# A change to a kernel

A Trainium2 kernel in raw Bass for eight cores. Each change is traced through the code before it is run; then its result is given, and at the end why.

## The inputs

The reference program's inputs, by name, type and shape, before any split over the cores:

~~~text
L0_attn_x: float32 [4, 4096, 1024]
L0_attn_qW: float32 [4, 256, 256]
L0_attn_qb: float32 [4, 256]
L0_attn_kW: float32 [4, 256, 256]
L0_attn_kb: float32 [4, 256]
L0_attn_vW: float32 [4, 256, 256]
L0_attn_vb: float32 [4, 256]
L0_attn_oW: float32 [4, 256, 256]
L0_attn_ob: float32 [4, 256]
L0_attn_J: float32 [1024]
L0_ffn_weight: float32 [1024, 1024]
L0_ffn_bias: float32 [1024]
L1_attn_Wq: float32 [1024, 1024]
L1_attn_bq: float32 [1024]
L1_attn_Wk: float32 [1024, 128]
L1_attn_bk: float32 [128]
L1_attn_Wv: float32 [1024, 128]
L1_attn_bv: float32 [128]
L1_attn_Wo: float32 [1024, 1024]
L1_attn_bo: float32 [1024]
L1_ffn_W_r: float32 [1024, 1024]
L1_ffn_W_k: float32 [1024, 1024]
L1_ffn_W_v: float32 [1024, 1024]
L1_ffn_mu_r: float32 [1024]
L1_ffn_mu_k: float32 [1024]
~~~

## The kernel

This version passes the check below. Parts that the changes do not touch are left out, as marked.

~~~python
import numpy as np
import ml_dtypes
import contextlib
import concourse.bass as bass
import concourse.mybir as mybir
from concourse.bass_utils import run_bass_kernel_spmd
F32 = mybir.dt.float32
BF16 = mybir.dt.bfloat16
F32R = mybir.dt.float32r
I32 = mybir.dt.int32
AF = mybir.ActivationFunctionType
ALU = mybir.AluOpType
AX = mybir.AxisListType
MAGIC = float(np.float32(1.5 * 2 ** 23))
D = 1024
SEQ = 4096
SPAN = 2176
NSL = SPAN // 128
QUAT_TAB = {
# ... lines 20 to 23 left out
}
BIAS_SGN = np.array([[1, -1, -1, -1], [1, 1, 1, -1], [1, -1, 1, 1], [1, 1, -1, 1]],
                    np.float32)
TILES = [(2048, 128), (0, 512), (512, 512), (1024, 512), (1536, 512)]
NT = len(TILES)
STEPS = [(T, c, s) for T, (a, w) in enumerate(TILES) for c in range(8) for s in range(32 * w // 512)]
NST = len(STEPS)
# ... lines 31 to 43 stand in the diff
    plan = {e: {} for e in ("pe", "dve", "act", "pool", "sp")}
    def put(e, it, *what):
        plan[e].setdefault(it, []).append(what)
    def chunk(T, j, o, z, b):
        put("pool", o, "xb", T, j)
        for i in range(8):
            put("pe", o + 2 * i, "o", T, j, i)
# ... lines 51 to 57 stand in the diff
        for i, f in enumerate((16, 18, 22, 24, 28, 30, 34, 36)):
            put("pe", b + f, "f", T, j, i)
        put("dve", b + 38, "z2", T, j)
# ... lines 61 to 81 stand in the diff
            chunk(T - 1, j, B + (12, 30, 50, 76)[j], B + (28, 46, 71, 92)[j], B + 108 + 32 * j)
            put("sp", B + 156 + 32 * j, "xld", T, j)
        put("sp", B + 92, "wld", T - 1, "f")
        put("sp", B + 241, "wld", T, "o")
    L = NT - 1
    B = BASE[L]
    put("pool", B + 100, "w1qkv")
    put("sp", B + 220, "x2", 4)
    for i in range(2):
        put("sp", B + 230, "x2", i)
    E = NST + 8
    put("sp", E, "wld", L, "f")
    put("sp", E + 1, "x2", 2)
# ... lines 95 to 97 left out
    def prep(i, at):
        for n, e in enumerate(at):
            put("pe", e, "pre", *i, n)
            put("dve" if n == 1 else "act", e + 0.5, "prev", *i, n)
    def last(j, o, z1, n1, q, z2, n2):
        put("pool", NST - 8 + 2 * j, "xb", L, j)
        for i in range(8):
            put("pe", o + 0.1 * i, "o", L, j, i)
# ... lines 106 to 112 stand in the diff
        for i in range(8):
            put("pe", q + 10.4 + 0.1 * i, "f", L, j, i)
        put("dve", z2, "z2", L, j)
        put("act", z2 + 3, "r2", L, j)
        put("dve", n2, "n2", L, j)
        put("sp", n2, "y2", L, j)
    last(0, E + 5, E + 8.6, E + 15.2, E + 24.2, E + 42.4, E + 54)
# ... lines 120 to 126 left out
    for j in range(4):
        e = E + 80 + 5 * j
        put("pe", e, "yt", L, j)
        put("act", e + 0.4, "yte", L, j)
        prep((3, j), [e + 0.5 + 0.45 * n for n in range(10)])
    for e in plan:
        plan[e] = {it: plan[e][it] for it in sorted(plan[e])}
# ... lines 134 to 160 left out
class Counts:
# ... lines 162 to 164 left out
    def handle(self, sem):
        if sem not in self.handles:
            self.handles[sem] = self.stack.enter_context(self.nc.semaphore("S_" + sem))
            self.n[sem] = 0
        return self.handles[sem]
    def up(self, sem, *key, by=1):
        h = self.handle(sem)
        self.n[sem] += by
        self.value[(sem,) + key] = self.n[sem]
        return h, by
    def at(self, sem, *key):
        if self.known and (sem,) + key not in self.known:
            raise KeyError((sem,) + key)
        return self.handle(sem), self.known.get((sem,) + key, 1)
def build_program(known):
    nc = bass.Bass("TRN2", target_bir_lowering=False)
    def din(name, shape, dt=F32):
        return nc.dram_tensor(name, shape, dt, kind="ExternalInput").ap()
    XF = din("XF", [D, SEQ])
    XST = din("XST", [SPAN, D])
    QW = din("QW", [4, 256, 256]); QB4 = din("QB4", [128, 8])
# ... lines 186 to 189 left out
    FW = din("FW", [D, D]); FB = din("FB", [1, D])
# ... lines 191 to 198 left out
    QD = nc.dram_tensor("QD", [8, 128, SPAN], BF16, kind="Internal").ap()
    WOD = nc.dram_tensor("WOD", [128, 8 * D], BF16, kind="Internal").ap()
    FWD = nc.dram_tensor("FWD", [128, 8 * D], BF16, kind="Internal").ap()
    OBD = nc.dram_tensor("OBD", [1, D], F32, kind="Internal").ap()
# ... lines 203 to 205 left out
    with (
        nc.sbuf_tensor("TY2", [128, 18496], F32) as TY2t,
        nc.sbuf_tensor("TY3", [128, 18944], F32) as TY3t,
        nc.sbuf_tensor("TE", [128, 20480], BF16) as TEt,
        nc.sbuf_tensor("TX", [128, 5120], F32) as TXt,
        nc.sbuf_tensor("BIASB", [128, 64], F32) as BIASB_t,
        nc.sbuf_tensor("SMALL", [128, 192], F32) as SMALL_t,
        nc.sbuf_tensor("IDB", [128, 128], BF16) as IDB_t,
        nc.psum_tensor("PALL", [128, 4096], F32) as PALL_t,
        stack,
        nc.Block() as block,
    ):
        C = Counts(nc, stack, known)
        up, at = C.up, C.at
        TY2 = TY2t.ap(); TY3 = TY3t.ap(); TE = TEt.ap(); TX = TXt.ap()
        BIASB = BIASB_t.ap(); SMALL = SMALL_t.ap(); PALL = PALL_t.ap(); IDB = IDB_t.ap()
        def bview(t, byte_off, cols):
            return t.bitcast(BF16)[:, byte_off // 2:byte_off // 2 + cols]
        def fview(t, byte_off, cols):
            return t.bitcast(F32)[:, byte_off // 4:byte_off // 4 + cols]
        def PB(b, a, n, dt=None):
            if dt is not None:
                return PALL.bitcast(dt)[:, 1024 * b + a: 1024 * b + a + n]
            return PALL[:, 512 * b + a: 512 * b + a + n]
# ... lines 230 to 235 left out
        def KTB(sgn, w, ih, half):
            a = (0 if sgn > 0 else 2048) + (w * 2 + ih) * 256 + half * 128
            return bview(TE, 24576, 4096)[:, a:a + 128]
        def QTB(sgn, w, ih, half):
            a = (0 if sgn > 0 else 2048) + (w * 2 + ih) * 256 + half * 128
            return bview(TE, 32768, 4096)[:, a:a + 128]
        VWB = bview(TE, 0, 8 * D)
        VPOS = bview(TY2, 61440, 2048)
        OPOS = bview(TY2, 57344, 2048)
        def OSTG(comp):
            return bview(TY2, 40960 + comp * 4096, 2048)
        VBST = fview(TY2, 36864, 1024)
        OBST = fview(TY2, 32768, 1024)
        OBROW = fview(TY2, 28672, 1024)
        def XA(p, c, a, n):
            if p == 0:
                return bview(TE, 16384, 4096)[:, c * 512 + a:c * 512 + a + n]
            return bview(TY3, 65536, 4096)[:, c * 512 + a:c * 512 + a + n]
        def SQ(h, j, n):
            return TX[:, h * 2048 + j * 512:h * 2048 + j * 512 + n]
        VBB = TX[:, 4096:5120]
        ONEF = TX[:, 0:128]
# ... lines 258 to 263 stand in the diff
        def QB(c, a, n, p0=0, np_=128):
            return TE[p0:p0 + np_, 16384 + c * 512 + a:16384 + c * 512 + a + n]
        def Z(j):
            return TX[:, (j % 4) * 1024:(j % 4 + 1) * 1024]
        FBB = TX[:, 4096:5120]
        def ATT(T, c):
            k = (8 * T + c - 8) % 10 * 512 if T else 4096 + 128 * c
            return bview(TY3, 65536, 5120)[:, k:k + TILES[T][1]]
        TQ = fview(TY2, 65792, 512)
        MQ = fview(TY2, 67840, 512)
        XD = bview(TY2, 69888, 1024)
        XDT = bview(TY2, 71936, 1024)
        def Y2O(T, j):
            return XD if T < NT - 1 else bview(TY2, 51200 + 2048 * j, 1024)
        def TEV(T):
            return "teva" if T == NT - 1 else "tev"
        FWB = bview(TY2, 34816, 8 * D)
        def WFF(T):
            return WB if T < NT - 1 else FWB
# ... lines 283 to 312 left out
        B1BB, EX, RL, DF, MF = (fview(TX, 4096 * k, D) for k in range(5))
        XK, SG, KA, AT1 = (bview(TY2, 65792 + 2048 * k, D) for k in range(4))
# ... lines 315 to 319 left out
            return bview(TY3, 71712 + 128 * hh, 512).rearrange("p (x c) -> p x c", c=256)[64 * hh:64 * hh + 64, :, 0:64]
        MU = fview(TY3, 72480, 16)
        def DEN(t, a, n):
            return SMALL[:, (t % 2) * 16 + a:(t % 2) * 16 + a + n]
        def NEGM(t, a, n):
            return SMALL[:, 32 + (t % 2) * 16 + a:32 + (t % 2) * 16 + a + n]
        UNITS = a_units()
# ... lines 327 to 332 stand in the diff
        pbank = {w: n % 4 for n, w in enumerate(PREP)}
        def part_of(i, j):
            return (0, TILES[q_tile(i)][1]) if j < 0 else (128 * j, 128)
        def readout(w):
            return ("yte",) + w[:2] if w[2] == "yt" else ("prevv" if w[2] == 1 else "prev",) + w
        CP = c_plan()
        tbank = {w: n % 2 for n, w in enumerate(w for w in CP["pe"] if w[0] in ("tp", "at", "xt"))}
        LASTB = (NT - 1, TILES[-1][1] // 128 - 1)
        def prev_chunk(T, j):
            if T == "w":
                return ("w", j - 1) if j else None
            if j:
                return (T, j - 1)
            return (T - 1, TILES[T - 1][1] // 128 - 1) if T else ("w", 7)
        @block.sync
        def _(y):
            y.dma_start(out=SMALL[:, 0:8], in_=JV).then_inc(*up("jload", by=16))
            y.dma_start(out=SMALL[:, 8:16], in_=KB4).then_inc(*up("kb4", by=16))
            y.dma_start(out=VBST, in_=VBI.broadcast_to([128, D])).then_inc(*up("vbst", by=16))
            y.dma_start(out=SMALL[:, 16:24], in_=QB4).then_inc(*up("qb4", by=16))
            y.dma_start(out=OBST, in_=OBI.broadcast_to([128, D])).then_inc(*up("obst", by=16))
            for comp in range(4):
                y.wait_ge(*at("ostg", comp))
# ... lines 356 to 397 stand in the diff
                        else:
                            y.wait_ge(*(at("omm", T, TILES[T][1] // 128 - 1, 1) if T < NT - 1 else at("pv", NST - 1)))
                            y.dma_start(out=WFF(T), in_=FWD).then_inc(*up("wld", T, which, by=16))
                    elif name == "xld":
                        T, j = k
# ... lines 403 to 409 stand in the diff
                        T, j = k
                        r0 = TILES[T][0] + 128 * j
                        y.wait_ge(*at("n2", T, j))
                        y.dma_start(out=Y2SP[r0:r0 + 128, :], in_=Y2O(T, j)).then_inc(*up("y2sp", T, j, by=16))
                    elif name == "x2":
                        i, = k
                        a, w = TILES[q_tile(i)]
                        y.wait_ge(*at("y2sp", q_tile(i), w // 128 - 1))
                        y.wait_ge(*at("sc", BASE[4] + (4 + i if i < 4 else 3) * SPP[4] - 1))
                        y.dma_start_transpose((bview(TY3, 24576 + 8192 * i, 4096) if i < 4 else XLAST
                                               ).rearrange("p (c n) -> p c n", n=w), Y2SP[a:a + w, :]
                                              ).then_inc(*up("x2_%d" % i, by=16))
            for n in range(NST):
                beside(n)
                T, c, s = STEPS[n]
                if s == SPP[T] - 1 and T + 1 < NT:
                    y.wait_ge(*at("sc", n))
                    q_load(T + 1, c)
            for it in BP["sp"]:
                if it >= NST:
                    beside(it)
            y.wait_ge(*at("y2sp", *LASTB))
            y.dma_start(out=B1BB, in_=B1O.broadcast_to([128, D])).then_inc(*up("b1o", by=16))
            y.dma_start(out=BAND, in_=BANDM).then_inc(*up("band", by=16))
            y.dma_start(out=MU[:, 0:8], in_=MUR).then_inc(*up("mu", by=16))
            y.dma_start(out=MU[:, 8:16], in_=MUK).then_inc(*up("mu", by=16))
            for name, t in CP["sp"]:
                y.wait_ge(*at("n4", t))
                y.dma_start(out=YOUT[128 * t:128 * t + 128, :], in_=Z4(t)).then_inc(*up("yout%d" % (t % 2), t, by=16))
            y.wait_ge(*at("yout0", NSL - 1))
            y.wait_ge(*at("yout1", NSL - 2))
        @block.gpsimd
        def _(g):
            def table(dst, W_ap, sem):
                g.dma_start(out=dst.rearrange("p (w h c) -> p w h c", h=2, c=256),
                            in_=W_ap.rearrange("w (h p) c -> p w h c", p=128)).then_inc(*up(sem, by=16))
            def x_load(i):
                src = XF[:, 512 * i:512 * i + 512].rearrange("(c p) n -> p c n", p=128)
# ... lines 448 to 454 stand in the diff
            table(bview(TE, 24576, 2048), KW, "kpos")
            x_load(0)
            table(VPOS, VW, "vpos")
            table(bview(TE, 32768, 2048), QW, "qpos")
            x_load(1)
            table(OPOS, OW, "opos")
            g.dma_start(out=IDB, in_=IDENT).then_inc(*up("idb", by=16))
            g.wait_ge(*at("obst"))
            for w in range(4):
                for ob in range(4):
                    d_, s_ = OBROW[0:1, ob * 256:(ob + 1) * 256], OBST[0:1, w * 256:(w + 1) * 256]
                    sgn = float(BIAS_SGN[ob, w])
                    if w == 0:
                        op = g.tensor_scalar(d_, s_, sgn, None, ALU.mult)
                    else:
                        if ob == 0:
                            g.wait_ge(*at("obw", w - 1))
                        op = g.tensor_tensor(d_, d_, s_, ALU.add if sgn > 0 else ALU.subtract)
                op.then_inc(*(up("obw", w) if w < 3 else up("obrow")))
            for i in range(2, 8):
                x_load(i)
            def weight(dst, W_ap, sem):
                g.dma_start(out=dst.rearrange("p (c n) -> p c n", c=8), in_=W_ap.rearrange("(c p) n -> p c n", p=128)
# ... lines 478 to 484 stand in the diff
                        g.tensor_tensor(Z(j), Z(j), OBB, ALU.add).then_inc(*up("xb", T, j))
                    elif name == "xf":
                        T, j = k
                        g.wait_ge(*at("fbb"))
                        g.wait_ge(*at("quant", T, j))
                        g.tensor_tensor(Z(j), Z(j), FBB, ALU.add).then_inc(*up("xf", T, j))
                    elif name == "w1qkv":
                        g.wait_ge(*at("sc", BASE[4] + 2 * SPP[4] - 1))
                        weight(W1QB, W1Q, "w1q")
                        g.wait_ge(*at("sc", BASE[4] + 3 * SPP[4] - 1))
                        weight(W1KB, W1K, "w1k")
                        weight(W1VB, W1V, "w1v")
                        g.dma_start(out=B1VB, in_=B1V.broadcast_to([128, 128])).then_inc(*up("b1v", by=16))
                    elif name == "w1o":
                        g.wait_ge(*at("omm", NT - 1, 3, 1))
                        weight(W1OB, W1O, "w1o")
                    elif name == "wk":
                        g.wait_ge(*at("pv", NST - 1))
                        g.wait_ge(*at("xb", NT - 1, 3))
                        weight(WKB, WKT, "wk")
                    else:
                        g.wait_ge(*at("fmm", NT - 1, 3, 1))
# ... lines 507 to 509 left out
            g.wait_ge(*at("y2sp", *LASTB))
# ... lines 511 to 513 left out
            for name, t, *k in CP["pool"]:
                if name == "resl":
# ... lines 516 to 519 left out
                    g.dma_start(out=Z3(t), in_=Y2SP[128 * t:128 * t + 128, :]).then_inc(*up("resl%d" % (t % 2), t, by=16))
                elif name == "res":
                    g.wait_ge(*at("b1o"))
                    g.wait_ge(*at("resl%d" % (t % 2), t))
                    g.tensor_tensor(Z3(t), Z3(t), B1BB, ALU.add).then_inc(*up("res", t))
# ... lines 525 to 547 left out
                elif name == "sq":
# ... lines 549 to 554 left out
                    g.tensor_tensor(KA[:, 512 * nh:512 * nh + 512], rl, rl, ALU.mult).then_inc(*up("sq2", t, nh))
                else:
                    g.wait_ge(*at("u", t, 0))
                    g.wait_ge(*at("u", t, 1))
                    g.tensor_tensor(Z4(t), Z4(t), X3(t), ALU.add).then_inc(*up("z4", t))
        @block.scalar
        def _(s):
            s.wait_ge(*at("jred"))
            s.activation(SMALL[:, 32:40], SMALL[:, 24:32], AF.Sin, accum_out=SMALL[:, 40:41]).then_inc(*up("sin"))
            for u, (kind, i, h) in enumerate(UNITS):
# ... lines 565 to 568 left out
                for j in range(4):
                    oc = h + 2 * j
                    s.wait_ge(*at("amm", u, j))
                    if j == 0:
                        s.wait_ge(*at("bias"))
                        if u >= 2:
                            before = [w for w in range(u) if UNITS[w][0] != "v" and UNITS[w][2] == h][-1]
                            s.wait_ge(*at("aev", before, 3))
                    s.activation(SQ(h, j, n), PB(4 * (u % 2) + j, 0, n), AF.Square,
                                 bias=BIASB[:, col + oc:col + oc + 1]).then_inc(*up("sq", u, j))
                s.wait_ge(*at("ssum", u))
                s.activation(SQ(h, 0, n), SQ(h, 0, n), AF.Ln, bias=1e-6).then_inc(*up("sqln", u))
                s.wait_ge(*at("sqln", u))
                s.activation(SQ(h, 0, n), SQ(h, 0, n), AF.Exp, scale=-0.5).then_inc(*up("rn", u))
            def rstd_b(name, T, j):
                base = 96 + 16 * j if name == "r1" else 160
                var = SMALL[:, base + 13:base + 14]
                s.wait_ge(*at(name + "v", T, j))
                s.activation(var, var, AF.Ln, bias=1e-5).then_inc(*up(name + "ln", T, j))
                s.wait_ge(*at(name + "ln", T, j))
# ... lines 589 to 594 stand in the diff
                    if name == "tev":
                        s.wait_ge(*at("tmm", T, j))
                        s.wait_ge(*at("fmm", *prev_chunk(T, j), 1))
                        s.activation(XDT, PB(4, 0, 1024, BF16), AF.Copy).then_inc(*up("teva", T, j))
                        continue
                    if name == "yte":
                        s.wait_ge(*at("yt", T, j))
# ... lines 602 to 605 left out
                        continue
# ... lines 607 to 613 left out
                    else:
                        dst, col = Q1(oc - 2, a, w), 30 + oc
                        if (T, j, oc) == PREP[2]:
                            s.wait_ge(*at("pvf", NT - 1, 7))
# ... lines 618 to 620 left out
            s.activation(ECOL, BIASB[:, 63:64], AF.Exp).then_inc(*up("ec"))
# ... lines 622 to 631 left out
            s.wait_ge(*at("y2sp", *LASTB))
            for name, t, *k in CP["act"]:
                if name == "ex":
                    p, = k
                    s.wait_ge(*at("mx", t, p))
                    for hh in (0, 1):
# ... lines 638 to 640 left out
                        op = s.activation(PX(t, p)[:, hh * 384:hh * 384 + 384], PB(2 * (p % 2) + hh, 0, 384), AF.Exp,
                                          bias=NEGM(t, c, 1), scale=1.0, accum_out=DEN(t, 8 * hh + p, 1))
# ... lines 643 to 670 left out
                elif name == "sg1":
                    s.wait_ge(*at("sga", t, 0))
                    s.wait_ge(*at("sga", t, 1))
                    s.activation(EX, EX, AF.Ln, bias=1.0).then_inc(*up("sg1", t))
                elif name == "sg2":
# ... lines 676 to 679 left out
                    s.activation(SG, EX, AF.Exp, scale=-1.0).then_inc(*up("sg2", t))
# ... lines 681 to 686 left out
                else:
# ... lines 688 to 690 left out
                    s.activation(var, var, AF.Ln, bias=1e-5).then_inc(*up(name + "ln", t))
                    s.wait_ge(*at(name + "ln", t))
                    s.activation(var, var, AF.Exp, scale=-0.5).then_inc(*up(name, t))
        @block.vector
        def _(v):
            def chain(op):
                op.then_inc(*up("dv", C.n.get("dv", 0)))
                v.wait_ge(C.handle("dv"), C.n["dv"])
# ... lines 699 to 706 left out
            v.tensor_scalar(bview(TE, 28672, 2048), bview(TE, 24576, 2048), -1.0, None, ALU.mult).then_inc(*up("kneg"))
            def bias_cols(col, src):
                for w in range(4):
                    for ob in range(4):
                        d_ = BIASB[:, col + 2 * ob:col + 2 * ob + 2]
                        s_ = SMALL[:, src + 2 * w:src + 2 * w + 2]
                        sgn = float(BIAS_SGN[ob, w])
# ... lines 714 to 723 left out
            bias_cols(0, 16).then_inc(*up("bias"))
            v.wait_ge(*at("vbst"))
            for w in range(4):
                for ob in range(4):
                    d_, s_ = VBB[:, ob * 256:(ob + 1) * 256], VBST[:, w * 256:(w + 1) * 256]
                    sgn = float(BIAS_SGN[ob, w])
# ... lines 730 to 735 left out
            v.tensor_scalar(BIASB[:, 63:64], PB(4, 0, 1), 0.1 / 1024.0, None, ALU.mult).then_inc(*up("cv"))
            def big_weight(dst, pos, comp):
                for ob in range(4):
                    w_idx, sgn = QUAT_TAB[(ob, comp)]
# ... lines 740 to 747 left out
            v.tensor_scalar(bview(TE, 36864, 2048), bview(TE, 32768, 2048), -1.0, None, ALU.mult).then_inc(*up("qneg"))
            for u, (kind, i, h) in enumerate(UNITS):
                if kind == "v":
                    for j in range(4):
# ... lines 752 to 757 left out
                        if sub == 14 and j == 0:
                            v.wait_ge(*at("obd"))
                        v.wait_ge(*at("amm", u, j))
                        v.tensor_tensor(VB(sub, a, 512), PB(4 * (u % 2) + j, 0, 512), VBB[:, a:a + 512], ALU.add
                                        ).then_inc(*up("aev", u, j))
# ... lines 763 to 766 left out
                    continue
                n = 512 if kind == "k" else TILES[q_tile(i)][1]
                col = 8 if kind == "k" else 0
                v.wait_ge(*at("sq", u, 1))
                v.tensor_tensor(SQ(h, 0, n), SQ(h, 0, n), SQ(h, 1, n), ALU.add).then_inc(*up("s01", u))
                v.wait_ge(*at("sq", u, 3))
                v.tensor_tensor(SQ(h, 2, n), SQ(h, 2, n), SQ(h, 3, n), ALU.add).then_inc(*up("s23", u))
                v.wait_ge(*at("s01", u))
                v.wait_ge(*at("s23", u))
# ... lines 776 to 803 stand in the diff
                    chain(v.tensor_tensor(TQ.rearrange("p (b w) -> p b w", w=32), zh, rb, ALU.mult))
                    chain(v.tensor_scalar(MQ.bitcast(I32), TQ.bitcast(I32), 0x7F800000, None, ALU.bitwise_and))
                    chain(v.tensor_scalar(MQ, MQ, 1.0, 1.5 * 2 ** 20, ALU.max, ALU.mult))
                    chain(v.tensor_tensor(TQ, TQ, MQ, ALU.add))
                    chain(v.tensor_tensor(TQ, TQ, MQ, ALU.subtract))
                    op = v.tensor_tensor(XD[:, nh * 512:nh * 512 + 512].rearrange("p (b w) -> p b w", w=32),
# ... lines 810 to 817 stand in the diff
                    if nh == 0:
                        v.wait_ge(*at(*base_ready))
                    v.wait_ge(*at(mm, T, j, nh))
                    v.tensor_tensor(zh, PB(4 + nh, 0, 512), zh, ALU.add).then_inc(*up(name, T, j, nh))
                for nh in range(2):
                    v.wait_ge(*at(name, T, j, nh))
                    op = v.bn_stats(SMALL[:, base + 6 * nh:base + 6 * nh + 6], Z(j)[:, nh * 512:nh * 512 + 512])
                chain(op)
# ... lines 826 to 845 stand in the diff
                        v.wait_ge(*at("r1", T, j))
                        v.tensor_scalar(Z(j), Z(j), SMALL[:, 108 + 16 * j:109 + 16 * j],
                                        SMALL[:, 109 + 16 * j:110 + 16 * j], ALU.subtract, ALU.mult
                                        ).then_inc(*up("n1", T, j))
                    elif name == "z2":
                        add_stats("z2", j, T, "fmm", 160, ("xf", T, j))
                    elif name == "prev":
# ... lines 853 to 861 left out
                        v.tensor_tensor(V1(1 + 4 * T + x // 128, w // 128).rearrange("p (c d) -> p c d", d=128),
                                        PB(pbank[(T, j, 1)], 0, w).rearrange("p (c d) -> p c d", d=128),
                                        B1VB.unsqueeze(1).broadcast_to([128, w // 128, 128]), ALU.add
                                        ).then_inc(*up("prevv", T, j, 1))
                    elif name == "n2":
                        v.wait_ge(*at("r2", T, j))
                        if T < NT - 1 and j + 1 < TILES[T][1] // 128:
                            v.wait_ge(*at("tmm", T, j + 1))
                        elif T < NT - 1 and j:
                            v.wait_ge(*at("y2sp", T, j - 1))
                        v.tensor_scalar(Y2O(T, j), Z(j), SMALL[:, 172:173], SMALL[:, 173:174], ALU.subtract, ALU.mult
                                        ).then_inc(*up("n2", T, j))
            def att_out(T, c):
# ... lines 875 to 880 left out
                v.tensor_scalar(NM, PB(6, 0, w), ECOL, None, ALU.mult).then_inc(*up("pvn", T, c))
                if w == 512:
                    v.tensor_scalar(DN[:, 0:256], PB(7, 0, 256), ECOL, None, ALU.mult).then_inc(*up("pvf", T, c))
                    v.wait_ge(*at("pvf", T, c))
                    v.reciprocal(DN[:, 0:256], DN[:, 0:256]).then_inc(*up("rcp", T, c))
# ... lines 886 to 903 left out
                v.tensor_tensor(ATT(T, c)[:, 0:w], NM, DN, ALU.mult).then_inc(*up("att", T, c))
# ... lines 905 to 914 left out
            v.wait_ge(*at("y2sp", *LASTB))
            NA_FIRST = 0 if HALF_AT["na"][0] < HALF_AT["na"][1] else 1
            for name, t, *k in CP["dve"]:
                if name == "mx":
# ... lines 919 to 923 left out
                    v.tensor_reduce(NEGM(t, 2 * p, 2), s_, AX.X, ALU.max, negate=True).then_inc(*up("mx", t, p))
# ... lines 925 to 944 left out
                elif name == "z3":
# ... lines 946 to 949 left out
                    v.tensor_tensor(zh, PB(6 + nh, 0, 512), zh, ALU.add).then_inc(*up("z3", t, nh))
# ... lines 951 to 972 left out
                elif name == "u":
# ... lines 974 to 978 left out
                    v.tensor_tensor(Z4(t)[:, nh * 512:nh * 512 + 512], PB(6 + nh, 0, 512), SG[:, nh * 512:nh * 512 + 512],
                                    ALU.mult).then_inc(*up("u", t, nh))
# ... lines 981 to 985 left out
        def _(t):
# ... lines 987 to 989 left out
            for u, (kind, i, h) in enumerate(UNITS):
# ... lines 991 to 1001 left out
                for j in range(4):
                    if u >= 2:
                        t.wait_ge(*at("aev", u - 2, j))
                    dst = PB(4 * (u % 2) + j, 0, n)
                    for ic in range(8):
# ... lines 1007 to 1009 left out
                        else:
                            w_idx, sgn = QUAT_TAB[(j, ic // 2)]
# ... lines 1012 to 1014 left out
                    op.then_inc(*up("amm", u, j))
# ... lines 1016 to 1065 left out
            bank = {4: ("aev", NU - 1, 0), 5: ("aev", NU - 1, 1)}
            def free(b):
                if bank[b]:
                    t.wait_ge(*at(*bank[b]))
            def product(name, T, j, i, lhs, weight, done):
                nh = i // 4
                if i % 4 == 0:
                    free(4 + nh)
                for ic in (2 * (i % 4), 2 * (i % 4) + 1):
                    op = t.matmul(PB(4 + nh, 0, 512), lhs(ic), weight[:, ic * D + nh * 512:ic * D + nh * 512 + 512],
                                  start=(ic == 0), stop=(ic == 7))
                if i % 4 == 3:
                    op.then_inc(*up(name, T, j, nh))
# ... lines 1079 to 1085 stand in the diff
                        product("omm", T, j, part[0], lambda ic: ATT(T, ic)[:, 128 * j:128 * j + 128],
                                WB, "z1")
# ... lines 1088 to 1098 stand in the diff
                        t.wait_ge(*at(*readout(PREP[n - 4])))
                        for c in range(8):
                            op = t.transpose(PB(pbank[PREP[n]], c * 128, 128, BF16), Y2O(T, j)[:, c * 128:c * 128 + 128],
                                             IDB)
                        op.then_inc(*up("yt", T, j))
                    elif name == "pre":
                        oc, = part
                        n = PREP.index((T, j, oc))
                        if oc == 0:
                            t.wait_ge(*(at("x2_%d" % T) if j < 0 else at("yte", NT - 1, j)))
# ... lines 1109 to 1116 left out
                        for x in range(0, w, 128 if oc == 1 else w):
                            for ic in range(8):
# ... lines 1119 to 1126 left out
                    else:
                        if part[0] == 0:
                            t.wait_ge(*at("wld", T, "f"))
                            t.wait_ge(*at(TEV(T), T, j))
                        product("fmm", T, j, part[0], lambda ic: XDT[:, 128 * ic:128 * ic + 128], WFF(T), "z2")
            t.wait_ge(*at("aev", NU - 2, 3))
            for n in range(NST + 8):
                if n < NST:
                    scores(n)
                if n == 1:
                    t.wait_ge(*at("aev", NU - 1, 3))
# ... lines 1138 to 1143 left out
            t.wait_ge(*at("y2sp", *LASTB))
# ... lines 1145 to 1157 left out
            for name, t_, *k in CP["pe"]:
# ... lines 1159 to 1181 left out
                elif name == "tp":
                    p, = k
                    b_ = 4 + tbank[("tp", t_, p)]
# ... lines 1185 to 1202 left out
                elif name in ("at", "xt"):
                    b_ = 4 + tbank[(name, t_)]
                    src = ATM1 if name == "at" else X3(t_)
# ... lines 1206 to 1246 left out
def make_inputs(core, inp):
    b = core // 2
    half = core % 2
# ... lines 1250 to 1301 left out
~~~

## The check

Each version is built for the chip and then run in the instruction-level simulator with its race detector on. The run must end, and the outputs must be finite and agree with the reference within bounds. A version can fail by a data race, a semaphore race, a deadlock, NaN or inf, wrong values, a read of memory that it has not written, or a refusal by the build. The simulator fills memory that was never written with NaN and refuses most reads of bytes that still belong to an earlier tile. The race detector takes semaphore waits and drains, with what follows from them, as order. Queue order serves between TensorE's matmuls and transposes, except in the row-tile case below; on another engine it does not order a compute instruction's write after an earlier compute instruction's read, whatever the distance. It also counts as data races, when nothing orders them, two engines on one PSUM bank and 32-partition quadrant, reads included; two matmuls from different row tiles of one tiling mode into one bank and quadrant; and two Pool instructions in which different Q7 cores both read or both write the same 16 partitions, the cores being counted from each operand's start partition. A wait on an engine's compute instruction covers its earlier compute instructions. Most reads of SBUF or PSUM bytes last written under another tensor's name are refused, padding included.

## Change 1, to the kernel above

~~~diff
--- before.py
+++ after.py
@@ -31,13 +31,21 @@
 SPP = [32 * w // 512 for a, w in TILES]
 BASE = [sum(8 * SPP[t] for t in range(T)) for T in range(NT + 1)]
 RING = 6
+QA = (0, 4)
+QB_TILES = (1, 2, 3)
+QP_START = (18, 96, 174)
+QP = [(i, h, j, QP_START[n] + 32 * h + 8 * j) for n, i in enumerate(QB_TILES) for h in (0, 1) for j in range(4)]
+W_AT = (20, 44, 68, 100, 124, 148, 178, 202)
+def w_bank(k):
+    busy = [n for n, q in enumerate(QP) if q[3] <= W_AT[k] + 16 < q[3] + 8]
+    return 5 - busy[0] % 2 if busy else 4
 def q_tile(i):
     return (i + 1) % NT
 def a_units():
     out = []
     for i in range(8):
         out += [("k", i, 0), ("k", i, 1), ("v", i, 0), ("v", i, 1)]
-        if i < NT:
+        if i in QA:
             out += [("q", i, 0), ("q", i, 1)]
     return out
 def b_plan():
@@ -51,7 +59,8 @@
         put("dve", z, "z1", T, j)
         put("act", z + 5, "r1", T, j)
         put("dve", z + 7, "n1", T, j)
-        put("dve", b, "quant", T, j)
+        put("dve", b, "quant", T, j, 0)
+        put("dve", b, "quant", T, j, 1)
         put("pool", b + 8, "xf", T, j)
         put("pe", b + 12, "t", T, j)
         put("dve", b + 13, "tev", T, j)
@@ -61,21 +70,37 @@
         put("act", b + 42, "r2", T, j)
         put("dve", b + 45, "n2", T, j)
         put("sp", b + 45, "y2", T, j)
+    put("pool", 0, "qw")
+    put("pool", 0.1, "qx", 1)
+    put("dve", 12, "qneg2")
+    for n, (i, h, j, at_) in enumerate(QP):
+        for x in range(4):
+            put("pe", at_ + 2 * x, "qp", i, h, j, x)
+        put("dve", at_ + 8, "qu", i, h, j)
+        put("pool", at_ + 9, "qs", i, h, j)
+        if j == 3:
+            put("act", at_ + 12, "qr", i, h)
+            put("dve", at_ + 15, "qm", i, h)
+            put("sp", at_ + 17, "qst", i, h)
+            if h == 1 and i < QB_TILES[-1]:
+                put("pool", at_ + 8, "qx", i + 1)
     for k in range(8):
-        b = BASE[1] + 6 + 16 * k
-        put("dve", b, "quant", "w", k)
-        put("pe", b + 12, "t", "w", k)
-        put("dve", b + 13, "tev", "w", k)
-        put("sp", max(b - 60, 0), "fw", k)
-    B = BASE[1] + 134
-    put("sp", B, "fwst")
-    put("sp", B + 2, "wld", 0, "o")
-    put("sp", B, "xld", 0, 0)
-    chunk(0, 0, B + 28, B + 44, B + 66)
-    put("sp", B + 44, "wld", 0, "f")
-    put("sp", B + 105, "wld", 1, "o")
+        put("dve", W_AT[k], "quant", "w", k, 0)
+        put("dve", W_AT[k] + 8, "quant", "w", k, 1)
+        put("pe", W_AT[k] + 16, "t", "w", k)
+        put("dve", W_AT[k] + 17, "tev", "w", k)
+        put("sp", max(W_AT[k] - 24, 0), "fw", k)
+        put("sp", W_AT[k] + 18, "fwst", k)
+    B = BASE[1]
+    put("sp", B + 174, "wld", 0, "o")
+    put("sp", B + 174, "xld", 0, 0)
+    put("sp", B + 190, "fbb")
+    put("sp", B + 192, "obb")
+    chunk(0, 0, B + 186, B + 202, B + 211)
+    put("sp", B + 203, "wld", 0, "f")
+    put("sp", B + 249, "wld", 1, "o")
     for j in range(4):
-        put("sp", B + 113 if j == 0 else B, "xld", 1, j)
+        put("sp", B + 258 if j == 0 else B + 200, "xld", 1, j)
     for T in range(2, NT):
         B = BASE[T]
         for j in range(4):
@@ -106,7 +131,8 @@
         put("dve", z1, "z1", L, j)
         put("act", z1 + 2.6, "r1", L, j)
         put("dve", n1, "n1", L, j)
-        put("dve", q, "quant", L, j)
+        put("dve", q, "quant", L, j, 0)
+        put("dve", q, "quant", L, j, 1)
         put("pool", q + 8, "xf", L, j)
         put("pe", q + 8.6, "t", L, j)
         put("act", q + 9.2, "tev", L, j)
@@ -258,6 +284,14 @@
         def QS(h, j, n):
             return bview(TY2, 65792 + h * 4096, 2048)[:, j * 512:j * 512 + n]
         WB = bview(TE, 0, 8 * D)
+        def QTB2(sgn, w, ih, half):
+            a = (0 if sgn > 0 else 2048) + (w * 2 + ih) * 256 + half * 128
+            return bview(TE, 0, 4096)[:, a:a + 128]
+        XQ = bview(TE, 8192, 4096)
+        QSTG = bview(TE, 28672, 2048)
+        def QU(j):
+            return TX[:, 2048 + 512 * j:2560 + 512 * j]
+        QSUM, QMUL = TX[:, 4096:4608], TX[:, 4608:5120]
         def EXPS(m):
             return bview(TE, 16384, RING * 1024)[:, (m % RING) * 1024:(m % RING + 1) * 1024]
         OBB = fview(TE, 28672, 1024)
@@ -327,6 +361,7 @@
         NU = len(UNITS)
         UIDX = {u: i for i, u in enumerate(UNITS)}
         BP = b_plan()
+        QP_BANK = {q[:3]: n % 2 for n, q in enumerate(QP)}
         PREP = [(i, -1, oc) for i in (4, 0, 1, 2) for oc in range(10)]
         for j in range(4):
             PREP += [(NT - 1, j, "yt")] + [(3, j, oc) for oc in range(10)]
@@ -356,42 +391,54 @@
                 y.dma_start(out=WOD[:, comp * 2048:(comp + 1) * 2048], in_=OSTG(comp)).then_inc(*up("wost", by=16))
             y.wait_ge(*at("obrow"))
             y.dma_start(out=OBD, in_=OBROW[0:1, :]).then_inc(*up("obd", by=16))
-            for i in range(NT):
+            def q_store(i, h, stage):
                 a, w = TILES[q_tile(i)]
+                y.dma_start(out=QD[h:8:2, :, a:a + w].rearrange("c p w -> p c w"),
+                            in_=stage.rearrange("p (c w) -> p c w", w=512)[:, :, 0:w]).then_inc(*up("qst%d" % h, i, by=16))
+            for i in QA:
                 for h in range(2):
                     y.wait_ge(*at("aev", UIDX[("q", i, h)], 3))
-                    y.dma_start(out=QD[h:8:2, :, a:a + w].rearrange("c p w -> p c w"),
-                                in_=bview(TY2, 65792 + h * 4096, 2048).rearrange("p (c w) -> p c w", w=512)[:, :, 0:w]
-                                ).then_inc(*up("qst%d" % h, i, by=16))
+                    q_store(i, h, bview(TY2, 65792 + h * 4096, 2048))
             def q_load(T, c):
                 a, w = TILES[T]
+                if T >= 2:
+                    y.wait_ge(*at("qst%d" % (c % 2), T - 1))
                 y.dma_start(out=QB(c, 0, w), in_=QD[c, :, a:a + w]).then_inc(*up("ql%d" % c, T, by=16))
-            y.wait_ge(*at("qst0", NT - 1))
-            y.wait_ge(*at("qst1", NT - 1))
+            y.wait_ge(*at("qst0", QA[-1]))
+            y.wait_ge(*at("qst1", QA[-1]))
             for c in range(8):
                 q_load(0, c)
             for dst, src_ap in ((BIASB[:, 32:40], B1Q), (BIASB[:, 40:41], B1K)):
                 y.dma_start(out=dst, in_=src_ap).then_inc(*up("b1", by=16))
-            y.wait_ge(*at("obd"))
-            y.wait_ge(*at("aev", UIDX[("k", 7, 1)], 3))
-            y.dma_start(out=OBB, in_=OBD.broadcast_to([128, D])).then_inc(*up("obb", by=16))
             y.wait_ge(*at("aev", NU - 1, 3))
-            y.dma_start(out=FBB, in_=FB.broadcast_to([128, D])).then_inc(*up("fbb", by=16))
             def beside(it):
                 for name, *k in BP["sp"].get(it, ()):
                     if name == "fw":
-                        if k[0] >= 4:
-                            y.wait_ge(*at("quant", "w", k[0] - 4))
-                        y.dma_start(out=Z(k[0]), in_=FW[128 * k[0]:128 * k[0] + 128, :]
-                                    ).then_inc(*up("zl%d" % (k[0] % 4), "w", k[0], by=16))
+                        if k[0] >= 2:
+                            y.wait_ge(*at("quant", "w", k[0] - 2))
+                        y.dma_start(out=Z(k[0] % 2), in_=FW[128 * k[0]:128 * k[0] + 128, :]
+                                    ).then_inc(*up("zl%d" % (k[0] % 2), "w", k[0], by=16))
                     elif name == "fwst":
-                        y.wait_ge(*at("tev", "w", 7))
-                        y.dma_start(out=FWD, in_=WB).then_inc(*up("fwst", by=16))
+                        y.wait_ge(*at("tev", "w", k[0]))
+                        y.dma_start(out=FWD.rearrange("p (c o) -> p c o", o=D)[:, :, 128 * k[0]:128 * k[0] + 128],
+                                    in_=XDT.rearrange("p (c o) -> p c o", o=128)).then_inc(*up("fwst", k[0], by=16))
+                    elif name == "qst":
+                        y.wait_ge(*at("qm", *k))
+                        q_store(*k, QSTG)
+                    elif name == "obb":
+                        y.wait_ge(*at("obd"))
+                        y.wait_ge(*at("qst1", QB_TILES[-1]))
+                        y.wait_ge(*at("qst0", QB_TILES[-1]))
+                        y.dma_start(out=OBB, in_=OBD.broadcast_to([128, D])).then_inc(*up("obb", by=16))
+                    elif name == "fbb":
+                        y.wait_ge(*at("qm", QB_TILES[-1], 1))
+                        y.dma_start(out=FBB, in_=FB.broadcast_to([128, D])).then_inc(*up("fbb", by=16))
                     elif name == "wld":
                         T, which = k
-                        y.wait_ge(*at("fwst"))
+                        y.wait_ge(*at("fwst", 7))
                         if which == "o":
                             y.wait_ge(*at("wost"))
+                            y.wait_ge(*at("qp", QB_TILES[-1], 1, 3))
                             if T:
                                 y.wait_ge(*at("fmm", T - 1, TILES[T - 1][1] // 128 - 1, 1))
                             y.dma_start(out=WB, in_=WOD).then_inc(*up("wld", T, which, by=16))
@@ -403,7 +450,7 @@
                         if T > 1 or T == 1 and j == 0:
                             y.wait_ge(*at("y2sp", T - 1, j))
                         else:
-                            y.wait_ge(*at("quant", "w", 4 + j))
+                            y.wait_ge(*(at("quant", "w", 7) if j < 2 else at("qm", QB_TILES[-1], 1)))
                         r0 = TILES[T][0] + 128 * j
                         y.dma_start(out=Z(j), in_=XST[r0:r0 + 128, :]).then_inc(*up("zl%d" % j, T, j, by=16))
                     elif name == "y2":
@@ -448,7 +495,7 @@
                 dst = (bview(TE, 16384, 4096) if i % 2 == 0 else bview(TY3, 65536, 4096)
                        ).rearrange("p (c n) -> p c n", n=512)
                 if i >= 2:
-                    kind = ("q" if i - 2 < NT else "v", i - 2, 1)
+                    kind = ("q" if i - 2 in QA else "v", i - 2, 1)
                     g.wait_ge(*at("amm", UIDX[kind], 3))
                 for c in range(0, 8, 4):
                     g.dma_start(out=dst[:, c:c + 4, :], in_=src[:, c:c + 4, :]).then_inc(*up("x%d" % (i % 2), i, by=16))
@@ -478,7 +525,29 @@
                             ).then_inc(*up(sem, by=16))
             def beside(it):
                 for name, *k in BP["pool"].get(it, ()):
-                    if name == "xb":
+                    if name == "qw":
+                        g.wait_ge(*at("amm", NU - 1, 3))
+                        table(bview(TE, 0, 2048), QW, "qpos2")
+                    elif name == "qx":
+                        i, = k
+                        if i > QB_TILES[0]:
+                            g.wait_ge(*at("qp", i - 1, 1, 3))
+                        g.dma_start(out=XQ.rearrange("p (c n) -> p c n", n=512), in_=XF[:, 512 * i:512 * i + 512
+                                    ].rearrange("(c p) n -> p c n", p=128)).then_inc(*up("xq", i, by=16))
+                    elif name == "qs":
+                        i, h, j = k
+                        g.wait_ge(*at("qu", i, h, j))
+                        if j == 0:
+                            if (i, h) != (QB_TILES[0], 0):
+                                g.wait_ge(*at("qm", *((i, 0) if h else (i - 1, 1))))
+                            g.tensor_tensor(QSUM, QU(0), QU(0), ALU.mult).then_inc(*up("qs", i, h, 0))
+                        else:
+                            g.tensor_tensor(QMUL, QU(j), QU(j), ALU.mult).then_inc(*up("qsm", i, h, j))
+                            g.wait_ge(*at("qsm", i, h, j))
+                            g.wait_ge(*at("qs", i, h, j - 1))
+                            g.tensor_tensor(QSUM, QSUM, QMUL, ALU.add).then_inc(*up("qs", i, h, j))
+                            g.wait_ge(*at("qs", i, h, j))
+                    elif name == "xb":
                         T, j = k
                         g.wait_ge(*at("obb"))
                         g.wait_ge(*at("zl%d" % j, T, j))
@@ -589,6 +658,12 @@
                 s.activation(var, var, AF.Exp, scale=-0.5).then_inc(*up(name, T, j))
             def beside(it):
                 for name, T, j, *k in BP["act"].get(it, ()):
+                    if name == "qr":
+                        s.wait_ge(*at("qs", T, j, 3))
+                        s.activation(QSUM, QSUM, AF.Ln, bias=1e-6).then_inc(*up("qln", T, j))
+                        s.wait_ge(*at("qln", T, j))
+                        s.activation(QSUM, QSUM, AF.Exp, scale=-0.5).then_inc(*up("qr", T, j))
+                        continue
                     if name in ("r1", "r2"):
                         rstd_b(name, T, j)
                         continue
@@ -776,28 +851,29 @@
                 v.tensor_tensor(SQ(h, 0, n), SQ(h, 0, n), SQ(h, 2, n), ALU.add).then_inc(*up("ssum", u))
                 v.wait_ge(*at("rn", u))
                 if kind == "q" and i:
-                    v.wait_ge(*at("qst%d" % h, i - 1))
+                    v.wait_ge(*at("qst%d" % h, QA[0]))
                 for j in range(4):
                     oc = h + 2 * j
                     dst = KB(oc, 512 * i, n) if kind == "k" else QS(h, j, n)
                     v.scalar_tensor_tensor(dst, PB(4 * (u % 2) + j, 0, n), BIASB[:, col + oc:col + oc + 1], SQ(h, 0, n),
                                            ALU.add, ALU.mult).then_inc(*up("aev", u, j))
-            def quant(T, j):
-                z = Z(j)
+            def quant(T, j, part):
+                z = Z(j % 2 if T == "w" else j)
                 bmax, scl, rec = SMALL[:, 0:32], SMALL[:, 32:64], SMALL[:, 64:96]
-                if T == "w":
-                    v.wait_ge(*at("zl%d" % (j % 4), "w", j))
-                else:
-                    v.wait_ge(*at("n1", T, j))
-                if prev_chunk(T, j):
-                    v.wait_ge(*at("tmm", *prev_chunk(T, j)))
-                if T != "w" and (T and j == 0 or T < NT - 1 and j > 1):
-                    v.wait_ge(*at("y2sp", *((T, j - 2) if j else prev_chunk(T, j))))
-                chain(v.tensor_reduce(bmax, z.rearrange("p (b w) -> p b w", w=32), AX.X, ALU.max,
-                                      apply_absolute_value=True))
-                chain(v.tensor_scalar(scl, bmax, 1.0 / 7.5, 1e-30, ALU.mult, ALU.max))
-                chain(v.reciprocal(rec, scl))
-                for nh in range(2):
+                if part == 0:
+                    if T == "w":
+                        v.wait_ge(*at("zl%d" % (j % 2), "w", j))
+                    else:
+                        v.wait_ge(*at("n1", T, j))
+                    if prev_chunk(T, j):
+                        v.wait_ge(*at("tmm", *prev_chunk(T, j)))
+                    if T != "w" and (T and j == 0 or T < NT - 1 and j > 1):
+                        v.wait_ge(*at("y2sp", *((T, j - 2) if j else prev_chunk(T, j))))
+                    chain(v.tensor_reduce(bmax, z.rearrange("p (b w) -> p b w", w=32), AX.X, ALU.max,
+                                          apply_absolute_value=True))
+                    chain(v.tensor_scalar(scl, bmax, 1.0 / 7.5, 1e-30, ALU.mult, ALU.max))
+                    chain(v.reciprocal(rec, scl))
+                for nh in (part,):
                     rb = rec[:, nh * 16:nh * 16 + 16].unsqueeze(2).broadcast_to([128, 16, 32])
                     sb = scl[:, nh * 16:nh * 16 + 16].unsqueeze(2).broadcast_to([128, 16, 32])
                     zh = z[:, nh * 512:nh * 512 + 512].rearrange("p (b w) -> p b w", w=32)
@@ -810,8 +886,9 @@
                                          TQ.rearrange("p (b w) -> p b w", w=32), sb, ALU.mult)
                     if nh == 0:
                         chain(op)
-                op.then_inc(*up("quant", T, j))
-                v.wait_ge(*at("quant", T, j))
+                    else:
+                        op.then_inc(*up("quant", T, j))
+                        v.wait_ge(*at("quant", T, j))
             def add_stats(name, j, T, mm, base, base_ready):
                 for nh in range(2):
                     zh = Z(j)[:, nh * 512:nh * 512 + 512]
@@ -826,20 +903,35 @@
                 v.bn_aggr(SMALL[:, base + 12:base + 14], SMALL[:, base:base + 12]
                           ).then_inc(*up("r1v" if name == "z1" else "r2v", T, j))
             def beside(it):
-                for name, T, j, *k in BP["dve"].get(it, ()):
-                    if name == "quant":
-                        quant(T, j)
+                for name, *k in BP["dve"].get(it, ()):
+                    if name == "qneg2":
+                        v.wait_ge(*at("qpos2"))
+                        v.tensor_scalar(bview(TE, 4096, 2048), bview(TE, 0, 2048), -1.0, None, ALU.mult
+                                        ).then_inc(*up("qneg2"))
+                        continue
+                    T, j, *k = k
+                    if name == "qu":
+                        x, = k
+                        v.wait_ge(*at("qp", T, j, x))
+                        v.tensor_scalar(QU(x), PB(4 + QP_BANK[(T, j, x)], 0, 512), BIASB[:, j + 2 * x:j + 2 * x + 1], None,
+                                        ALU.add).then_inc(*up("qu", T, j, x))
+                    elif name == "qm":
+                        v.wait_ge(*at("qr", T, j))
+                        if (T, j) != (QB_TILES[0], 0):
+                            v.wait_ge(*(at("qst0", T) if j else at("qst1", T - 1)))
+                        for x in range(4):
+                            op = v.tensor_tensor(QSTG[:, 512 * x:512 * x + 512], QU(x), QSUM, ALU.mult)
+                        op.then_inc(*up("qm", T, j))
+                        v.wait_ge(*at("qm", T, j))
+                    elif name == "quant":
+                        quant(T, j, *k)
                     elif name == "tev":
                         v.wait_ge(*at("tmm", T, j))
-                        src = PB(4, 0, 1024, BF16)
-                        if T == "w":
-                            v.tensor_copy(WB.rearrange("p (c o) -> p c o", o=D)[:, :, j * 128:j * 128 + 128],
-                                          src.rearrange("p (c o) -> p c o", o=128)).then_inc(*up("tev", T, j))
-                        else:
-                            p = prev_chunk(T, j)
-                            if p[0] != "w":
-                                v.wait_ge(*at("fmm", *p, 1))
-                            v.tensor_copy(XDT, src).then_inc(*up("tev", T, j))
+                        src = PB(w_bank(j) if T == "w" else 4, 0, 1024, BF16)
+                        p = prev_chunk(T, j)
+                        if p:
+                            v.wait_ge(*(at("fwst", p[1]) if p[0] == "w" else at("fmm", *p, 1)))
+                        v.tensor_copy(XDT, src).then_inc(*up("tev", T, j))
                     elif name == "z1":
                         add_stats("z1", j, T, "omm", 96 + 16 * j, ("xb", T, j))
                     elif name == "n1":
@@ -1079,7 +1171,21 @@
                     bank[4 + nh] = (done, T, j, nh)
             def beside(it):
                 for name, T, j, *part in BP["pe"].get(it, ()):
-                    if name == "o":
+                    if name == "qp":
+                        x, piece = part
+                        b_ = 4 + QP_BANK[(T, j, x)]
+                        if piece == 0:
+                            free(b_)
+                            t.wait_ge(*at("qneg2"))
+                            t.wait_ge(*at("xq", T))
+                        for ic in (2 * piece, 2 * piece + 1):
+                            w_idx, sgn = QUAT_TAB[(x, ic // 2)]
+                            op = t.matmul(PB(b_, 0, 512), QTB2(sgn, w_idx, ic % 2, j), XQ[:, 512 * ic:512 * ic + 512],
+                                          start=(ic == 0), stop=(ic == 7))
+                        if piece == 3:
+                            op.then_inc(*up("qp", T, j, x))
+                            bank[b_] = ("qu", T, j, x)
+                    elif name == "o":
                         if part[0] == 0:
                             t.wait_ge(*at("wld", T, "o"))
                             t.wait_ge(*at("att", T, 7))
@@ -1088,11 +1194,12 @@
                     elif name == "t":
                         t.wait_ge(*at("quant", T, j))
                         t.wait_ge(*at("idb"))
-                        free(4)
+                        b_ = w_bank(j) if T == "w" else 4
+                        free(b_)
                         for c in range(8):
-                            op = t.transpose(PB(4, c * 128, 128, BF16), XD[:, c * 128:c * 128 + 128], IDB)
+                            op = t.transpose(PB(b_, c * 128, 128, BF16), XD[:, c * 128:c * 128 + 128], IDB)
                         op.then_inc(*up("tmm", T, j))
-                        bank[4] = (TEV(T), T, j)
+                        bank[b_] = (TEV(T), T, j)
                     elif name == "yt":
                         n = PREP.index((T, j, "yt"))
                         t.wait_ge(*at("n2", T, j))
~~~

### Trace

1. Hunks in order.
 - Constants: QA=(0,4), QB_TILES=(1,2,3), 24 `QP` entries, W_AT, `w_bank`. `a_units` keeps q units only for i in QA.
 - `b_plan`: quant split in two parts; new qw, qx, qneg2, qp, qu, qs, qr, qm, qst; new times for w, fw, fwst, fbb, obb and tile 0.
 - Buffers: QTB2 (TE bytes 0–8191), XQ (8192–16383), QSTG (28672–32767), QU (TX 2048–4095), QSUM and QMUL (TX 4096–5119).
 - Sync: `q_store`, waits in `q_load`, Z(k%2) for fw, a fwst per block, moved fbb and obb, new xld waits.
 - Pool, Activation, Vector, PE: the new handlers, and banks 4/5 through QP_BANK and `w_bank`.

2. Phase A. There are 8·4+2·2=36 units, so NU-1=35 is odd and the last v unit stays in banks 4–7, as `bank = {4: ("aev", NU - 1, 0), ...}` expects. `x_load(3)` waits on ("v",1,1), the last unit of i=1; `x_load(2)` on ("q",0,1). Does q unit 4 overwrite QS before q 0 is stored? `v.wait_ge(*at("qst%d" % h, QA[0]))` holds it.

3. Table load over VWB. "qw" waits `amm NU-1,3`, so the PE has finished VWB before the DMA to bytes 0–4095. "qx" 1 at 0.1 sorts after it on the Pool queue, so the same wait covers XQ. qneg2 waits qpos2 and writes 4096–8191. qp waits qneg2 and xq. The Pool driver loop is in left-out lines, so how it visits key 0.1 is not shown.

4. Values. QTB2 indexes exactly like QTB. XF columns 512·i for i=1 are 512–1023, and q_tile(1)=2 has a=512. The bias column j+2x equals h+2x, matching `oc = h + 2 * j`. The new path adds bias, squares, sums four, applies Ln(+1e-6), Exp(-0.5) and multiplies: the same arithmetic as in phase A. Starts and stops run over ic 0..7.

5. Banks. Transposes fall at 36, 60, 84, 116, 140, 164, 194, 218. At 36 the running product is n=2 (34–41, bank 4), so w_bank gives 5; at 60, n=5 in bank 5 gives 4; at 84 none gives 4. Then 116: n=10, 5; 140: n=13, 4; 164: 4; 194: n=18, 5; 218: n=21, 4. No transpose enters an open accumulation bank. At 36, `free(5)` waits on qu n=1 (Vector at 34); n=3 at 42 then waits tev w0 (37). Last: n=22 at 222 in bank 4 waits tev w7 (219). The PSUM page's bank-by-quadrant collision rule is met by these waits on each reader.

6. QU reuse. Group base g: qu at g+8…g+32, qs at g+9…g+33, qr g+36, qm g+39; the next group's first qu is g+40. Could that qu overwrite QU(0) under a reader? qm waits qr, which waits qs 3, so Pool reads are finished, and `v.wait_ge(*at("qm", T, j))` closes Vector's own reads.

7. QSUM and QMUL. In j=1, qsm is written and waited on, qs 0 is waited on, the add runs, and its qs is waited on before QMUL is rewritten. In the next group j=0 waits the previous qm. Activation's in-place Ln and Exp have qln between them. The first write follows VBB's reads through qu on Vector.

8. QSTG. qm(1,1) waits qst0(1), qm(2,0) waits qst1(1), qm(2,1) waits qst0(2). So each store is read out before overwrite. The DMA page warns against two DMAs in flight on one semaphore: qst0 goes 16 (i=0), 32 (i=4), 48, 64, 80; the first two are separated by the wait in step 2, 48 follows Sync's own wait on QA[-1], and 64 follows qm(1,1). There is no overlap.

9. QD readback. `q_load(2,0)` is issued after n=95 and waits qst0(1), issued at 59; qst1(1) is at 91. Tile 3 begins at n=351 with its stores by 169; tile 4's stores end at 247. The T=1 load is covered by Sync's wait on qst QA[-1].

10. w blocks. fw 2 (44) waits quant w0, whose part 1 is at 28; fw 7 (178) waits quant w5 at 156. zl0 and zl1 therefore hold one DMA each. quant w0 writes TQ and XD over QS: its zl wait follows a load issued after Sync's waits on qst(4), so both staged halves have been read. Part 1 reads scl and rec, kept from part 0; the Vector items between write none of SMALL 0–95 in printed lines.

11. XDT. tev k waits fwst k-1, so XDT is not overwritten during its store, and fwst has one DMA in flight. FWD columns 128k…128k+127 of each c match the former WB layout. tev(0,0) waits fwst 7; `wld` waits fwst 7 too.

12. Hand-over. WB's first load waits qp(3,1,3), the PE's last read of QTB2 and XQ. Z(0) for (0,0) waits quant w7; Z(2), Z(3) for T=1 wait qm(3,1). FBB waits qm(3,1), which orders both QSUM and QMUL reads. OBB waits both final qst, since it shares QSTG's bytes. The removed `aev k 7 1` wait is implied by this later point.

13. Deadlock question, Sync order: 238 wld (qp at 236), 247 qst (qm at 245), 254 fbb, 256 obb, 264 xld and 267 wld f (omm at 264). xb(0,0) on Pool at 250 waits obb; nothing before 256 on Sync needs a later Pool item. wld 1 "o" at 313 follows fmm at 311; xld(1,0) at 322 follows y2 at 320, before chunk(1,0) at 332. No cycle appears.

14. Operands. Pool works only in SBUF from partition 0; the PSUM read is Vector's; the F32-to-BF16 DMAs are issued from Pool, as the Trainium skill's DMA page requires for casts. Unpackings match their puts: qp gives part=(j, piece), qr gives (i,h), and qneg2 branches before `T, j, *k = k`.

15. Weighing. No printed line leaves an access unordered. The riskiest new access is QSTG's rewrite under its store, closed by the qst waits in qm; next is the bank 4/5 sharing, closed by `free(b_)`. Residual doubt lies in left-out loops and aliases. The forecast is a pass.

Verdict before the run: it passes the check (chance of passing: 83 in 100).

### Result

The version passed the check. It also gave the right result on a Trainium2 chip.

## Why change 1 passed

A near version failed with a data race:

~~~text
RaceCondition: Single-core race (core 0)
WRITE(TX) without proper synchronization with prior op READ(TX) which is Pool instruction #44, but this WRITE is only synchronized with Pool instructions through #29.
Prior Instruction I-431 :  PL TensorTensor out=[dt.float32@TX_set+4096:[[5120, 128], [1, 512]]] in=[dt.float32@TX_set+2048:[[5120, 128], [1, 512]], dt.float32@TX_set+2048:[[5120, 128], [1, 512]]] op=AluOpType.mult  update:S[S_qs]++1
[cut]
~~~

From that version to this one:

~~~diff
--- before.py
+++ after.py
@@ -80,7 +80,7 @@
         put("pool", at_ + 9, "qs", i, h, j)
         if j == 3:
-            put("act", at_ + 22, "qr", i, h)
-            put("dve", at_ + 24, "qm", i, h)
-            put("sp", at_ + 25, "qst", i, h)
+            put("act", at_ + 12, "qr", i, h)
+            put("dve", at_ + 15, "qm", i, h)
+            put("sp", at_ + 17, "qst", i, h)
             if h == 1 and i < QB_TILES[-1]:
                 put("pool", at_ + 8, "qx", i + 1)
@@ -101,5 +101,5 @@
     put("sp", B + 249, "wld", 1, "o")
     for j in range(4):
-        put("sp", B + 254 if j == 0 else B + 200, "xld", 1, j)
+        put("sp", B + 258 if j == 0 else B + 200, "xld", 1, j)
     for T in range(2, NT):
         B = BASE[T]
~~~

The tightest place is QU(0), `TX[:, 2048:2560]`. For a group starting at g with h=0, the four `qu` fall at g+8 to g+32, Pool's squares at g+9 to g+33, and the h=1 group's first `qu` at g+40. Here `qr` stands at g+36 and `qm` at g+39. On Vector, `qm` therefore precedes that rewrite. It waits `qr`, which waits `at("qs", T, j, 3)`, so Pool's earlier reads are covered.

The near version put `qm` at `at_ + 24`, g+48, so the rewrite at g+40 came first, with no wait on Pool's square. The message names the reader: a Pool mult with both inputs at TX 2048, output at 4096 and `S_qs`, which is the j=0 square of QU(0). The write is unnamed; the only printed write to those columns that comes after this square with no wait on it is Vector's `qu` for x=0: "only synchronized with Pool instructions through #29", not #44.

The deciding rule is the checker's: a write after another engine's read needs a semaphore path. The architecture page likewise says engines synchronize only through semaphores. By the code, the late `qm` would also have multiplied a QU(0) already rewritten (not run separately). The other changed line, the `xld` of Z(0), writes TX 0 to 1023 and is no part of this race. By the code, at B + 254 it would stand on Sync before the `y2` at B + 256 whose count it waits for, a separate deadlock that the message does not report.

The trace in hindsight. Step 6 decided it: it found the g+39 against g+40 margin and the wait chain that the near version breaks. One phrase there is too wide: "the next group's first qu is g+40" holds from h=0 to h=1; from h=1 to the next tile it is g+54 (78-32+8), so the tight case was the one tested. The other numbers recount correctly: 36 units, the eight transpose times, store counts 16 to 80. Step 3 left open how Pool's left-out loop visits key 0.1, and step 10 spoke only of printed lines; the pass settles both for this version.

To carry over. When work is split into slots on several engines and a buffer is reused by the next group, compare the slot of the rewrite with the slot of the instruction whose wait covers the other engine's reads; moving that instruction later can remove the order.
